# A change to a kernel

A Trainium2 kernel in raw Bass. Each change is traced through the code before it is run; then its result is given, and at the end why.

## The inputs

The reference program's inputs, by name, type and shape:

~~~text
x: float32 [128, 64, 256]
cond_256: float32 [128, 64]
L0_cond_weight: float32 [256]
L0_cond_bias: float32 [256]
L0_cond_lin_w: float32 [256, 64]
L0_cond_lin_b: float32 [256]
L1_cond_attn_gamma_w: float32 [256, 64]
L1_cond_attn_beta_w: float32 [256, 64]
L1_cond_W_q: float32 [256, 256]
L1_cond_W_k: float32 [256, 256]
L1_cond_W_v: float32 [256, 256]
L1_cond_W_o: float32 [256, 256]
L1_cond_attn_alpha_w: float32 [256, 64]
L1_cond_ffn_gamma_w: float32 [256, 64]
L1_cond_ffn_beta_w: float32 [256, 64]
L1_cond_gate_w: float32 [1024, 256]
L1_cond_hidden_w: float32 [1024, 256]
L1_cond_out_w: float32 [256, 1024]
L1_cond_out_b: float32 [256]
L1_cond_ffn_alpha_w: float32 [256, 64]
~~~

## The kernel

This version passes the check below. Parts that the changes do not touch are left out, as marked.

~~~python
from contextlib import ExitStack
import concourse.bass as bass
from concourse import mybir
ALU = mybir.AluOpType
ACT = mybir.ActivationFunctionType
F32 = mybir.dt.float32
F32R = mybir.dt.float32r
AX_X = mybir.AxisListType.X
P = 128
BATCH, SEQ, D = 128, 64, 256
HEADS, DH, HID, COND = 16, 16, 1024, 64
TOKENS = BATCH * SEQ
KT = D // P
HT = HID // P
BLK = 512
TILES = BLK // P
NBLK = TOKENS // BLK
PART = BLK // 2
PSEQ = PART // SEQ
NPART = 2 * NBLK
HALF = P // 2
NC = 4
VW = 2 * DH
SCALE = (HEADS / D) ** 0.5
LN_EPS, RMS_EPS = 1e-5, 1e-6
SHIFT, A_GAMMA, A_BETA, A_ALPHA, F_GAMMA, F_BETA, F_ALPHA = range(7)
WQ, WK, WV, WO = range(4)
LN_W, LN_B, LIN_B, OUT_B = range(4)
RES = 5
FFN_AT = 12
FIRST_SLOT = -8
FFN_STEPS = 4 * NPART
LAST_SLOT = FFN_AT + FFN_STEPS + 2
WCHUNK = 12
SPLITS = {-4: (0, 1), -3: (2,), -2: (3,), 0: (4,), 1: (5,), 2: (6,), 3: (7,), 4: (8,), 5: (9,), 6: (10,), 7: (11,)}
OUT_W_AT = -1
QUAD = 32
def conditioned_block(nc, x, cond_t, mod_w, feat_vecs, attn_w, gate_w, hidden_w, out_w, identity, head_mask, out_t):
    with ExitStack() as ctx:
        def sb(name, shape, dt=F32):
            return ctx.enter_context(nc.sbuf_tensor(name, shape, dt))
        def sem(name):
            return ctx.enter_context(nc.semaphore(name))
        psum = ctx.enter_context(nc.psum_tensor("psum", [P, 8, BLK], F32))
        bank = [psum[:, i] for i in range(8)]
        gate_bank, hidden_bank, y_bank = bank[0], bank[1], bank[2]
        turn_bank, norm_bank, work = bank[0], bank[1], bank[7]
        score_bank = bank[3:7]
        scores = psum[:, 3:7, 0:2 * SEQ].rearrange("p r (a k) -> p r a k", k=SEQ)
        attended_t = psum[:, 3:7, 2 * SEQ:4 * SEQ].rearrange("p s (h t) -> p h s t", h=2)
        mod = sb("mod", [P, 7, KT, BATCH])
        vecs = sb("vecs", [P, 4, KT])
        w_sq = sb("w_sq", [P, KT])
        ident = sb("ident", [P, P])
        mean_col = sb("mean_col", [P, 1])
        minus_half = sb("minus_half", [P, TILES])
        mask = sb("mask", [P, 4])
        pair = sb("pair", [P, 2])
        shift_vec = sb("shift_vec", [P, KT])
        scaled_bias = sb("scaled_bias", [P, KT])
        w_hi = sb("w_hi", [P, 4, KT, D], F32R)
        w_lo = sb("w_lo", [P, 4, KT, D], F32R)
# ... lines 63 to 75 left out
        xn_lo = sb("xn_lo", [P, KT, PART], F32R)
        q_heads = sb("q_heads", [P, 2, KT, PSEQ, SEQ])
        w_raw = sb("w_raw", [P, 4 * KT * D])
        k_heads = sb("k_heads", [P, 2, KT, PSEQ, 2 * SEQ])
        v_diag = sb("v_diag", [P, 2, PSEQ, 2 * NC, VW])
        least = [sb(f"least{i}", [P, 8]) for i in range(2)]
        row_sum = [sb(f"row_sum{i}", [P, 8]) for i in range(2)]
        inv_sum = [sb(f"inv_sum{i}", [P, 8]) for i in range(2)]
        probs = [sb(f"probs{i}", [P, 8 * SEQ]) for i in range(2)]
        probsT = [sb(f"probsT{i}", [P, NC * P]) for i in range(2)]
        att_hi = sb("att_hi", [P, 2, PART], F32R)
        att_lo = sb("att_lo", [P, 2, PART], F32R)
# ... lines 88 to 100 left out
        mod_stage = k_heads[0:COND].rearrange("p a b c d -> p (a b c d)")
        cond_sb = probs[0]
        loaded, mod_loaded, attn_loaded = sem("loaded"), sem("mod_loaded"), sem("attn_loaded")
        half_loaded, rest_loaded = sem("half_loaded"), sem("rest_loaded")
# ... lines 105 to 117 left out
        k_mm, k_out, q_mm, q_out, v_mm, v_out = (sem("k_mm"), sem("k_out"), sem("q_mm"), sem("q_out"),
                                                 sem("v_mm"), sem("v_out"))
        scored, least_made = sem("scored"), sem("least_made")
        scores_read, exp_made = sem("scores_read"), sem("exp_made")
        sum_made, inv_sum_made, probs_made = sem("sum_made"), sem("inv_sum_made"), sem("probs_made")
        probs_turned, probsT_out, attended = sem("probs_turned"), sem("probsT_out"), sem("attended")
        att_hi_made, att_lo_made, wo_mm = sem("att_hi_made"), sem("att_lo_made"), sem("wo_mm")
# ... lines 125 to 131 left out
        def is_part(m):
            return 0 <= m < NPART
        def is_seq(g):
            return 0 <= g < BATCH
        def is_step(f):
            return 0 <= f < FFN_STEPS
        def wide(g):
            return g < FFN_AT and g % 2 == 0
        def is_group(grp):
            return is_part(grp + 2) or is_part(grp - 2)
        def norm_step(s):
            return 3 if s == -2 else 2 if s == -1 else s % PSEQ
        def norm_cols(grp, n):
            return slice(0 if is_part(grp + 2) else 2 * n, 4 * n if is_part(grp - 2) else 2 * n)
        def part_mod(row, m):
            return mod[:, row, :, m * PSEQ:(m + 1) * PSEQ].unsqueeze(3).broadcast_to([P, KT, PSEQ, SEQ])
        def kt_mod(row, kt, m):
            return mod[:, row, kt, m * PSEQ:(m + 1) * PSEQ].unsqueeze(2).broadcast_to([P, PSEQ, SEQ])
        def by_seq(ap):
            return ap.rearrange("p (s t) -> p s t", t=SEQ)
        def kt_by_seq(ap):
            return ap.rearrange("p k (s t) -> p k s t", t=SEQ)
        def res_part(m):
            return x_res[:, m // 2 % RES, :, m % 2 * PART:(m % 2 + 1) * PART]
        def proj_bank(w, m):
            return y_bank if m == 0 and w in (WQ, WV) else work
        def by_kt(ap):
            return ap.rearrange("p (k c) -> p k c", k=KT)
        def mod_bank(i, width):
            return bank[(0, 2, 3, 4)[i // 4]][:, i % 4 * P:i % 4 * P + width]
        def split_cols(w, i):
            return w[:, i].rearrange("p k d -> p (k d)")
        def raw_weight(i):
            return w_raw[:, i * KT * D:(i + 1) * KT * D]
        def ffn_cols(w, c):
            return w[:].rearrange("p w c -> p (w c)")[:, c * BLK:(c + 1) * BLK]
        def raw_cols(c):
            return ffn_raw[c // 4 % 2][:, c % 4 * BLK:(c % 4 + 1) * BLK]
        @block.sync
        def _(sp):
            def load_x(b):
                sp.dma_start(xin[b % 2][:], x[b * BLK:(b + 1) * BLK, :].rearrange("(t p) d -> p t d", p=P)
                             ).then_inc(x_loaded[b % 2], 16)
            def load_half(i):
                sp.dma_start(xin[0][:, 2 * i:2 * i + 2], x[i * PART:(i + 1) * PART, :].rearrange("(t p) d -> p t d", p=P)
                             ).then_inc(half_loaded if i == 0 else x_loaded[0], 16)
            def load_mod(first, last, signal):
                sp.dma_start(mod_stage[:, first * D:last * D].rearrange("p (w d) -> p w d", d=D),
                             mod_w[first:last].rearrange("w c d -> c w d")).then_inc(signal, 16)
            def store(m):
                sp.wait_ge(y_made, m + 1)
                sp.dma_start(out_t.rearrange("(k p) c -> p k c", p=P)[:, :, m * PART:(m + 1) * PART], res_part(m)
                             ).then_inc(stored[m // 2 % RES], 16)
            sp.dma_start(cond_sb[0:COND, 0:BATCH], cond_t).then_inc(mod_loaded, 16)
            load_mod(SHIFT, A_BETA, mod_loaded)
            load_half(0)
            sp.dma_start(ident[:], identity).then_inc(loaded, 16)
            sp.dma_start(vecs[:], feat_vecs).then_inc(loaded, 16)
            sp.dma_start(mask[:], head_mask).then_inc(loaded, 16)
# ... lines 191 to 212 left out
        def _(pe):
            def three_pass(out, stat_hi, stat_lo, mov_hi, mov_lo, first, last):
                pe.matmul(out, stat_hi, mov_hi, start=first, stop=False)
                pe.matmul(out, stat_hi, mov_lo, start=False, stop=False)
                return pe.matmul(out, stat_lo, mov_hi, start=False, stop=last)
            def modulation(first, rows):
                for i in range(first * KT, (first + rows) * KT):
                    row, kt = i // KT, i % KT
                    mm = pe.matmul(mod_bank(i, P), mod_stage[:, row * D + kt * P:row * D + (kt + 1) * P],
                                   cond_sb[0:COND, 0:BATCH], start=True, stop=True)
                mm.then_inc(mod_mm, 1)
            def norm_bank_read(j, grp):
                if j == 0 and is_part(grp + 2):
                    pe.wait_ge(res_made, 2 * (grp + 2) + 2)
                if j == 1 and is_group(grp):
                    pe.wait_ge(ms_out, grp + 3)
                if j == 2 and is_part(grp + 2):
                    pe.wait_ge(scaled_a, grp + 3)
                if j == 2 and is_part(grp - 2):
                    pe.wait_ge(scaled_f, grp - 1)
            def norm_bank_free(s):
                norm_bank_read(norm_step(s - 1), (s - 1) // PSEQ)
                if s - FFN_AT >= 1:
                    pe.wait_ge(prod_made, min(s - FFN_AT, FFN_STEPS))
            def turn_x(m):
                pe.wait_ge(x_normed, m + 1)
                for i in range(2):
                    for kt in range(KT):
                        mm = pe.transpose(norm_bank[:, kt * PART + i * P:kt * PART + (i + 1) * P],
                                          xin[m // 2 % 2][:, m % 2 * 2 + i, kt * P:(kt + 1) * P], ident[:])
                mm.then_inc(x_turned, 1)
            def mean_squares(grp):
                if is_part(grp + 2):
                    pe.wait_ge(sq_sum_a, grp + 3)
                    for i in range(2):
                        mm = pe.matmul(norm_bank[:, i:i + 1], square_sum_a[:, i * P:(i + 1) * P], mean_col[:],
                                       start=True, stop=True)
                if is_part(grp - 2):
                    pe.wait_ge(sq_sum_f, grp - 1)
                    for i in range(2):
                        mm = pe.matmul(norm_bank[:, 2 + i:3 + i], square_sum_f[:, i * P:(i + 1) * P], mean_col[:],
                                       start=True, stop=True)
                mm.then_inc(ms_mm, 1)
            def spread_inverses(grp):
                pe.wait_ge(inv_made, grp + 3)
                cols = norm_cols(grp, 1)
                for i in range(cols.start, cols.stop):
                    mm = pe.transpose(norm_bank[:, i * P:(i + 1) * P], mean_sq[:, i:i + 1].broadcast_to([P, P]),
                                      ident[:])
                mm.then_inc(inv_spread, 1)
            def project(w, m):
                out = proj_bank(w, m)
                for mt in range(KT):
                    for kt in range(KT):
                        mm = three_pass(out[:, mt * PART:(mt + 1) * PART], w_hi[:, w, kt, mt * P:(mt + 1) * P],
                                        w_lo[:, w, kt, mt * P:(mt + 1) * P], xn_hi[:, kt], xn_lo[:, kt],
                                        kt == 0, kt == KT - 1)
                return mm
            def keys(m):
                if m == 0:
# ... lines 273 to 281 left out
            def queries(m):
                if m >= 1:
                    pe.wait_ge(k_out, m + 1)
                project(WQ, m).then_inc(q_mm, 1)
            def values(m):
                pe.wait_ge(q_out, m + 1)
                for t in range(2):
                    tok = slice(t * P, (t + 1) * P)
                    for kt in range(KT):
                        mm = three_pass(proj_bank(WV, m)[:, t * D:(t + 1) * D], xn_hi[:, kt, tok], xn_lo[:, kt, tok],
                                        w_hi[:, WV, kt], w_lo[:, WV, kt], kt == 0, kt == KT - 1)
                mm.then_inc(v_mm, 1)
            def attention_out(m):
                pe.wait_ge(att_lo_made, m + 1)
                pe.wait_ge(v_out, min(m + 3, NPART))
                if m + 3 > NPART:
                    pe.wait_ge(gated_a_made, m)
                for mt in range(KT):
                    for hh in range(2):
                        mm = three_pass(work[:, mt * PART:(mt + 1) * PART], w_hi[:, WO, hh, mt * P:(mt + 1) * P],
                                        w_lo[:, WO, hh, mt * P:(mt + 1) * P], att_hi[:, hh], att_lo[:, hh],
                                        hh == 0, hh == 1)
                mm.then_inc(wo_mm, 1)
            def score_banks_free(s):
                if is_seq(s - 1):
                    pe.wait_ge(scores_read, s)
                if s % PSEQ == 3 and is_part(s // PSEQ - 1):
                    pe.wait_ge(att_lo_made, s // PSEQ)
            def score(g):
                m, j = g // PSEQ, g % PSEQ
                if j == 0:
                    pe.wait_ge(q_out, m + 1)
                if g == 0:
                    pe.wait_ge(mod_out, 4)
                for kt in range(KT):
                    for r in range(4):
                        rows = slice(r * QUAD, (r + 1) * QUAD)
                        mm = pe.matmul(score_bank[r][kt * SEQ:(kt + 1) * SEQ, 0:2 * SEQ], q_heads[rows, m % 2, kt, j],
                                       k_heads[rows, m % 2, kt, j], start=True, stop=True)
                mm.then_inc(scored, 1)
            def turn_probs(g):
                pe.wait_ge(probs_made, g + 1)
                if g >= 1:
                    pe.wait_ge(probsT_out, g)
                if g + 2 - FFN_AT >= 1:
                    pe.wait_ge(act_made, g + 2 - FFN_AT)
                for r in range(4):
                    mm = pe.transpose(turn_bank[:, r * P:(r + 1) * P], probs[g % 2][:, r * P:(r + 1) * P], ident[:])
                mm.then_inc(probs_turned, 1)
            def times_values(g):
                m, j = g // PSEQ, g % PSEQ
                if j == 0:
                    pe.wait_ge(v_out, m + 1)
                pe.wait_ge(probsT_out, g + 1)
                for hh in range(2):
                    for c in range(NC):
                        at = (2 * hh + c % 2) * P + c // 2 * SEQ
                        mm = pe.matmul(score_bank[j][c * VW:(c + 1) * VW, (2 + hh) * SEQ:(3 + hh) * SEQ],
                                       v_diag[:, m % 2, j, 2 * c + hh], probsT[g % 2][:, at:at + SEQ],
                                       start=True, stop=True)
                mm.then_inc(attended, 1)
            def up(out, which, t, m):
                for kt in range(KT):
                    cols = slice(kt * HID + t * P, kt * HID + (t + 1) * P)
                    mm = three_pass(out, ffn_hi[:, which, cols], ffn_lo[:, which, cols], xf_hi[m % 2][:, kt],
                                    xf_lo[m % 2][:, kt], kt == 0, kt == KT - 1)
                return mm
            def gate(f):
                m, q = f // PSEQ, f % PSEQ
                if f == 0:
                    pe.wait_ge(ffn_lo_made, WCHUNK)
                if q == 0:
                    pe.wait_ge(lo_f, m + 1)
                if f >= 1:
                    pe.wait_ge(act_made, f)
                if is_seq(f + FFN_AT - 2):
                    pe.wait_ge(probsT_out, f + FFN_AT - 1)
                for u in range(2):
                    mm = up(gate_bank[:, u * PART:(u + 1) * PART], 0, 2 * q + u, m)
                mm.then_inc(gate_mm, 1)
            def hidden(f):
                m, q = f // PSEQ, f % PSEQ
                if f >= 1:
                    pe.wait_ge(prod_made, f)
                norm_bank_read(norm_step(f + FFN_AT), (f + FFN_AT) // PSEQ)
                for u in range(2):
                    mm = up(hidden_bank[:, u * PART:(u + 1) * PART], 1, 2 * q + u, m)
                mm.then_inc(hidden_mm, 1)
            def down(f):
                m, q = f // PSEQ, f % PSEQ
# ... lines 372 to 376 left out
                for mt in range(KT):
                    for u in range(2):
# ... lines 379 to 382 left out
                        if q == 0 and mt == 0 and u == 0:
                            pe.matmul(by_kt(y_bank), ffn_hi[:, 2, cols],
                                      prod_hi[f % 2][:].rearrange("p (b c) -> p b c", b=3)[:, 0:3:2],
                                      start=True, stop=False)
                        else:
                            pe.matmul(out, ffn_hi[:, 2, cols], hi, start=False, stop=False)
                        pe.matmul(out, ffn_hi[:, 2, cols], prod_lo[f % 2][:, tok], start=False, stop=False)
                        mm = pe.matmul(out, ffn_lo[:, 2, cols], hi, start=False,
                                       stop=q == 3 and mt == KT - 1 and u == 1)
                mm.then_inc(out_mm, 1)
            pe.wait_ge(mod_loaded, 16 * 2)
            modulation(SHIFT, 2)
            pe.wait_ge(loaded, 16 * 3)
            pe.wait_ge(consts_set, 1)
            for s in range(FIRST_SLOT, LAST_SLOT):
                grp, j, f = s // PSEQ, s % PSEQ, s - FFN_AT
                if is_seq(s - 2):
                    turn_probs(s - 2)
                score_banks_free(s)
                if is_seq(s - 3):
                    times_values(s - 3)
                if is_seq(s):
                    score(s)
                norm_bank_free(s)
                if j == 0 and is_part(grp + 2):
                    turn_x(grp + 2)
                if norm_step(s) == 1 and is_group(grp) and s >= 0:
                    mean_squares(grp)
                if norm_step(s) == 2 and is_group(grp) and s >= -4:
                    spread_inverses(grp)
                if s == FIRST_SLOT + 1:
                    mean_squares(grp)
                if s == FIRST_SLOT + 2:
                    spread_inverses(grp)
                if s == FIRST_SLOT + 1:
                    pe.wait_ge(rest_loaded, 16)
                    modulation(A_BETA, 2)
                if s == FIRST_SLOT + 2:
                    modulation(F_GAMMA, 3)
                if s == 0:
                    values(0)
                if j == 0 and is_part(grp + 1):
                    keys(grp + 1)
                if j == 1 and is_part(grp + 1):
                    queries(grp + 1)
                if s == FIRST_SLOT + 5:
                    mean_squares(grp)
                if j == 2 and 1 <= grp + 1 < NPART:
                    values(grp + 1)
                if j == 3 and is_part(grp - 1):
                    attention_out(grp - 1)
                if is_step(f):
                    gate(f)
                    hidden(f)
                if is_step(f - 1):
                    down(f - 1)
        @block.vector
        def _(dve):
            def token_stats(b, t):
                if t == 0:
                    dve.wait_ge(x_loaded[b % 2], 16 * (b // 2 + 1))
                    if b >= 1:
                        dve.wait_ge(var_made, b + 1)
                op = dve.bn_stats(stats[:, t], xin[b % 2][:, t])
                if t == TILES - 1:
                    op.then_inc(stats_made, 1)
# ... lines 449 to 463 left out
            def half_stats(i):
                dve.wait_ge(half_loaded if i == 0 else x_loaded[0], 16)
                for t in (2 * i, 2 * i + 1):
                    op = dve.bn_stats(stats[:, t], xin[0][:, t])
                op.then_inc(stats_made, 1)
                merge_stats(0, i + 1, slice(2 * i, 2 * i + 2))
            def normalise_half(b, i, no):
                dve.wait_ge(rstd_made, no)
                for t in (2 * i, 2 * i + 1):
                    op = dve.tensor_scalar(xin[b][:, t], xin[b][:, t], mean[b][:, t:t + 1], rstd[b][:, t:t + 1],
                                           ALU.subtract, ALU.mult)
                op.then_inc(x_normed, 1)
            def make_residual(m):
                b = m // 2
                if m == 0:
                    dve.wait_ge(shift_made, 3)
                if b == 3:
                    dve.wait_ge(ffn_lo_made, WCHUNK)
                if m % 2 == 0 and b >= RES:
                    dve.wait_ge(stored[b % RES], 16 * 2 * (b // RES))
                dve.wait_ge(x_turned, m + 1)
                for kt in range(KT):
                    dve.scalar_tensor_tensor(out=by_seq(res_part(m)[:, kt]), in0=by_seq(norm_bank[:, kt * PART:(kt + 1) * PART]),
                                             scalar=w_sq[:, kt:kt + 1], in1=kt_mod(SHIFT, kt, m),
                                             op0=ALU.mult, op1=ALU.add).then_inc(res_made, 1)
            def find_least(g):
                dve.wait_ge(scored, g + 1)
                if g >= 2:
                    dve.wait_ge(scores_read, g - 1)
                dve.tensor_reduce(least[g % 2][:].rearrange("p (r a) -> p r a", r=4), scores, AX_X, ALU.min
                                  ).then_inc(least_made, 1)
            def centre(g):
                dve.wait_ge(least_made, g + 1)
                if g >= 2:
                    dve.wait_ge(probs_turned, g - 1)
                dve.tensor_tensor(probs[g % 2][:].rearrange("p (r a k) -> p r a k", r=4, k=SEQ), scores,
                                  least[g % 2][:].rearrange("p (r a) -> p r a", r=4).unsqueeze(3)
                                  .broadcast_to([P, 4, 2, SEQ]), ALU.subtract).then_inc(scores_read, 1)
            def invert_sums(g):
                if wide(g):
                    dve.wait_ge(exp_made, sum(wide(i) for i in range(g + 1)))
                else:
                    dve.wait_ge(scores_read, g + 1)
                dve.tensor_reduce(row_sum[g % 2][:], probs[g % 2][:].rearrange("p (h k) -> p h k", k=SEQ), AX_X,
                                  ALU.add).then_inc(sum_made, 1)
                dve.wait_ge(sum_made, g + 1)
                if g >= 2:
                    dve.wait_ge(probs_made, g - 1)
                dve.reciprocal(inv_sum[g % 2][:], row_sum[g % 2][:]).then_inc(inv_sum_made, 1)
            def attended_lo(m):
                dve.wait_ge(att_hi_made, m + 1)
                dve.tensor_tensor(kt_by_seq(att_lo[:]), attended_t, kt_by_seq(att_hi[:].bitcast(F32)), ALU.subtract
                                  ).then_inc(att_lo_made, 1)
            def gate_attention(m):
                if m == 0:
                    dve.wait_ge(mod_out, 4)
                dve.wait_ge(wo_mm, m + 1)
                if m >= 1:
                    dve.wait_ge(resid_made, m)
                dve.tensor_tensor(kt_by_seq(gated_a[:]), kt_by_seq(by_kt(work)), part_mod(A_ALPHA, m), ALU.mult
                                  ).then_inc(gated_a_made, 1)
            def mean_squares_out(grp):
                dve.wait_ge(ms_mm, grp + 3)
                if grp >= -1:
                    dve.wait_ge(inv_spread, grp + 2)
                cols = norm_cols(grp, 1)
                dve.tensor_scalar(mean_sq[:, cols], norm_bank[:, cols], RMS_EPS, None, ALU.add).then_inc(ms_out, 1)
            def scale_by_rms(normed, first):
                return dve.tensor_tensor(normed[:], normed[:],
                                         norm_bank[:, first:first + PART].unsqueeze(1).broadcast_to([P, KT, PART]),
                                         ALU.mult)
            def scale_a(m):
                dve.wait_ge(inv_spread, m + 1)
                dve.wait_ge(gamma_a, m + 1)
                scale_by_rms(normed_a, 0).then_inc(scaled_a, 1)
            def scale_f(m):
                dve.wait_ge(inv_spread, m + 5)
                dve.wait_ge(gamma_f, m + 1)
                scale_by_rms(normed_f, PART).then_inc(scaled_f, 1)
            def ffn_split_lo(m):
                dve.wait_ge(hi_f, m + 1)
                dve.tensor_tensor(xf_lo[m % 2][:], normed_f[:], xf_hi[m % 2][:].bitcast(F32), ALU.subtract
                                  ).then_inc(lo_f, 1)
            def activate(f):
                dve.wait_ge(tanh_made, f + 1)
                if f >= 1:
                    dve.wait_ge(prod_made, f)
                dve.scalar_tensor_tensor(out=act_gate, in0=tanh[:], scalar=1.0, in1=gate_bank,
                                         op0=ALU.add, op1=ALU.mult).then_inc(act_made, 1)
            def product(f):
                dve.wait_ge(act_made, f + 1)
                dve.wait_ge(hidden_mm, f + 1)
                if f >= 1:
                    dve.wait_ge(prod_lo_made, f)
                dve.tensor_tensor(prod, hidden_bank, act_gate, ALU.mult).then_inc(prod_made, 1)
            def product_lo(f):
                dve.wait_ge(prod_hi_made, f + 1)
                if f >= 2:
                    dve.wait_ge(out_mm, f - 1)
                dve.tensor_tensor(prod_lo[f % 2][:], prod, prod_hi[f % 2][:, 0:BLK].bitcast(F32), ALU.subtract
                                  ).then_inc(prod_lo_made, 1)
# ... lines 565 to 574 left out
            def split_ffn_weights(c):
                dve.wait_ge(ffn_hi_made, c + 1)
                dve.scalar_tensor_tensor(out=ffn_cols(ffn_lo, c), in0=raw_cols(c), scalar=1.0 if c < 8 else 0.5,
                                         in1=ffn_cols(ffn_hi, c).bitcast(F32), op0=ALU.mult, op1=ALU.subtract
                                         ).then_inc(ffn_lo_made, 1)
            def split_attention_weights(w):
                dve.wait_ge(w_hi_made, w + 1)
                dve.tensor_tensor(split_cols(w_lo, w), raw_weight(w), split_cols(w_hi, w).bitcast(F32), ALU.subtract
                                  ).then_inc(w_lo_made, 1)
# ... lines 584 to 590 left out
            normalise_half(0, 0, 1)
            dve.wait_ge(shift_made, 2)
            dve.wait_ge(mod_out, 1)
            for kt in range(KT):
                op = dve.tensor_scalar(mod[:, SHIFT, kt], mod[:, SHIFT, kt], vecs[:, LN_W, kt:kt + 1],
                                       shift_vec[:, kt:kt + 1], ALU.mult, ALU.add)
            op.then_inc(shift_made, 1)
            half_stats(1)
            for s in range(FIRST_SLOT, LAST_SLOT):
                grp, j, f = s // PSEQ, s % PSEQ, s - FFN_AT
                if is_step(f - 1):
                    product_lo(f - 1)
                if is_seq(s):
                    find_least(s)
                    if wide(s):
                        centre(s)
                if j == 0 and is_part(grp + 2):
                    make_residual(grp + 2)
                if j == 1 and is_group(grp):
                    mean_squares_out(grp)
                if norm_step(s) == 2 and is_part(grp + 2):
                    scale_a(grp + 2)
                if j == 2 and is_part(grp - 1):
                    attended_lo(grp - 1)
                if j == 2 and is_part(grp - 2):
                    scale_f(grp - 2)
                if j == 1 and is_part(grp - 4):
                    gate_ffn(grp - 4)
# ... lines 619 to 636 left out
                if is_step(f):
                    activate(f)
                if is_seq(s):
                    invert_sums(s)
                if is_step(f):
# ... lines 642 to 649 left out
        def _(act):
            def square_a(m):
                act.wait_ge(res_made, 2 * m + 2)
                if m >= 1:
                    act.wait_ge(sq_sum_a, m)
                act.activation(squares_a[:], res_part(m), ACT.Square).then_inc(squared_a, 1)
            def square_f(m):
                act.wait_ge(resid_made, m + 1)
                if m >= 1:
                    act.wait_ge(sq_sum_f, m)
                act.activation(squares_f[:], res_part(m), ACT.Square).then_inc(squared_f, 1)
            def split_hi_a(m):
                act.wait_ge(xn_a, m + 1)
                if m >= 1:
                    act.wait_ge(v_mm, m)
                act.activation(xn_hi[:], normed_a[:], ACT.Copy).then_inc(hi_a, 1)
            def split_hi_f(m):
                act.wait_ge(xn_f, m + 1)
                if m >= 2:
                    act.wait_ge(hidden_mm, PSEQ * (m - 1))
                act.activation(xf_hi[m % 2][:], normed_f[:], ACT.Copy).then_inc(hi_f, 1)
            def keys_out(m):
                act.wait_ge(k_mm, m + 1)
                if m >= 2:
                    act.wait_ge(scored, PSEQ * (m - 1))
                for a in range(2):
                    op = act.activation(k_heads[:, m % 2, :, :, a * SEQ:(a + 1) * SEQ], kt_by_seq(by_kt(work)),
                                        ACT.Copy, scale=pair[:, a:a + 1])
                op.then_inc(k_out, 1)
            def queries_out(m):
                act.wait_ge(q_mm, m + 1)
                if m >= 2:
                    act.wait_ge(scored, PSEQ * (m - 1))
                act.activation(q_heads[:, m % 2].rearrange("p k s t -> p (k s t)"), proj_bank(WQ, m), ACT.Copy, scale=-SCALE
                               ).then_inc(q_out, 1)
            def values_out(m):
# ... lines 686 to 688 left out
                for s in range(2):
                    for ho in range(2):
                        src = proj_bank(WV, m)[s * HALF:(s + 1) * HALF].rearrange("p (t c w) -> p t c w", t=2, w=VW)
                        dst = v_diag[ho * HALF:(ho + 1) * HALF, m % 2].rearrange("p (t s) c w -> p t s c w", s=2)
                        op = act.activation(dst[:, :, s, :, ho * DH:(ho + 1) * DH],
                                            src[:, :, :, ho * DH:(ho + 1) * DH], ACT.Copy)
                op.then_inc(v_out, 1)
            def exponentials(g):
                if wide(g):
                    act.wait_ge(scores_read, g + 1)
                    act.activation(probs[g % 2][:], probs[g % 2][:], ACT.Exp, scale=-1.0).then_inc(exp_made, 1)
                    return
                act.wait_ge(least_made, g + 1)
                if g % PSEQ == 2 and is_part(g // PSEQ - 1):
                    act.wait_ge(att_lo_made, g // PSEQ)
                if g >= 2:
                    act.wait_ge(probs_turned, g - 1)
                for h in range(8):
                    op = act.activation(probs[g % 2][:, h * SEQ:(h + 1) * SEQ], scores[:, h // 2, h % 2], ACT.Exp,
                                        bias=least[g % 2][:, h:h + 1], scale=-1.0)
                op.then_inc(scores_read, 1)
            def probs_out(g):
                act.wait_ge(probs_turned, g + 1)
                if g >= 2:
                    act.wait_ge(attended, g - 1)
                act.activation(probsT[g % 2][:], turn_bank, ACT.Copy).then_inc(probsT_out, 1)
            def attended_hi(m):
                g = PSEQ * (m + 1) + 2
                act.wait_ge(attended, PSEQ * (m + 1))
                if is_seq(g):
                    act.wait_ge(scores_read if wide(g) else least_made, g + 1)
                if m >= 1:
                    act.wait_ge(wo_mm, m)
                act.activation(kt_by_seq(att_hi[:]), attended_t, ACT.Copy).then_inc(att_hi_made, 1)
            def half_tanh(f):
                act.wait_ge(gate_mm, f + 1)
                if f >= 1:
                    act.wait_ge(act_made, f)
                act.activation(tanh[:], gate_bank, ACT.Tanh, scale=0.5).then_inc(tanh_made, 1)
            def product_hi(f):
                act.wait_ge(prod_made, f + 1)
                if f >= 2:
                    act.wait_ge(out_mm, f - 1)
                act.activation(prod_hi[f % 2][:, 0:BLK], prod, ACT.Copy).then_inc(prod_hi_made, 1)
            def split_ffn_weights(c):
                if c % 8 == 0:
                    act.wait_ge(ffn_loaded, 32 + 2 * c)
                act.activation(ffn_cols(ffn_hi, c), raw_cols(c), ACT.Copy,
                               scale=1.0 if c < 8 else 0.5).then_inc(ffn_hi_made, 1)
            def mod_rows(rows, first):
                width = (rows.stop - rows.start) * KT * P
                act.activation(mod[:, rows].rearrange("p w k s -> p (w k s)"), mod_bank(first, width), ACT.Copy
                               ).then_inc(mod_out, 1)
            def split_attention_weights():
                act.wait_ge(attn_loaded, 16)
                for w in (WQ, WK, WV, WO):
                    act.activation(split_cols(w_hi, w), raw_weight(w), ACT.Copy).then_inc(w_hi_made, 1)
            act.wait_ge(consts_set, 1)
            act.activation(probsT[0][:, 0:1], mean_col[:], ACT.Tanh)
            act.wait_ge(loaded, 16 * 3)
            act.wait_ge(mod_mm, 1)
            for kt in range(KT):
                op = act.activation(mod[:, SHIFT, kt], mod_bank(kt, P), ACT.Tanh, bias=vecs[:, LIN_B, kt:kt + 1])
            op.then_inc(mod_out, 1)
            mod_rows(slice(A_GAMMA, A_GAMMA + 1), 2)
            act.wait_ge(v_cleared, 1)
            act.activation(prod_hi[0][:, BLK:], v_diag[:].rearrange("p a s c w -> p (a s c w)")[:, 0:PART], ACT.Copy
                           ).then_inc(zeros_made, 1)
            act.wait_ge(pairs_made, 1)
            for s in range(FIRST_SLOT, LAST_SLOT):
                grp, j, f = s // PSEQ, s % PSEQ, s - FFN_AT
                if is_seq(s - 2):
                    probs_out(s - 2)
                if s == 0:
                    split_hi_a(1)
                if j == 0 and is_part(grp - 2):
                    square_f(grp - 2)
                if j == 0 and is_part(grp + 2):
                    square_a(grp + 2)
                if s == FIRST_SLOT:
                    split_attention_weights()
                    act.wait_ge(mod_mm, 2)
                    mod_rows(slice(A_BETA, A_ALPHA + 1), 4)
                if j == 2 and is_part(grp - 1):
                    attended_hi(grp - 1)
                if j == 3 and is_part(grp + 2) and s != -1:
                    split_hi_a(grp + 2)
                if j == 3 and is_part(grp - 2):
                    split_hi_f(grp - 2)
                if s == FIRST_SLOT + 3:
                    act.wait_ge(mod_mm, 3)
                    act.activation(mod[:, F_GAMMA:F_BETA + 1].rearrange("p w k s -> p (w k s)"),
                                   mod_bank(8, 4 * P), ACT.Copy)
                    mod_rows(slice(F_ALPHA, F_ALPHA + 1), 12)
                if is_seq(s):
                    exponentials(s)
                if is_step(f):
# ... lines 786 to 803 left out
        def _(pool):
            def token_rstd(b):
                pool.wait_ge(var_made, b + 2)
                pool.tensor_tensor(rstd[b % 2][:], rstd[b % 2][:], minus_half[:], ALU.pow).then_inc(rstd_made, 1)
            def half_rstd(i):
                tiles = slice(2 * i, 2 * i + 2)
                pool.wait_ge(var_made, i + 1)
                pool.tensor_tensor(rstd[0][:, tiles], rstd[0][:, tiles], minus_half[:, tiles], ALU.pow
                                   ).then_inc(rstd_made, 1)
            def inverse_rms(grp):
                pool.wait_ge(ms_out, grp + 3)
                cols = norm_cols(grp, 1)
                pool.tensor_tensor(mean_sq[:, cols], mean_sq[:, cols], minus_half[:, cols], ALU.pow
                                   ).then_inc(inv_made, 1)
            def sum_squares_a(m):
                pool.wait_ge(squared_a, m + 1)
                if m >= 1:
                    pool.wait_ge(ms_mm, m)
                pool.tensor_tensor(square_sum_a[:], squares_a[:, 0], squares_a[:, 1], ALU.add).then_inc(sq_sum_a, 1)
            def sum_squares_f(m):
                pool.wait_ge(squared_f, m + 1)
                if m >= 1:
                    pool.wait_ge(ms_mm, m + 4)
                pool.tensor_tensor(square_sum_f[:], squares_f[:, 0], squares_f[:, 1], ALU.add).then_inc(sq_sum_f, 1)
# ... lines 828 to 835 left out
            def apply_beta_a(m):
                if m == 0:
                    pool.wait_ge(mod_out, 3)
                pool.wait_ge(scaled_a, m + 1)
                pool.tensor_tensor(kt_by_seq(normed_a[:]), kt_by_seq(normed_a[:]), part_mod(A_BETA, m), ALU.add
                                   ).then_inc(xn_a, 1)
            def split_lo_a(m):
                pool.wait_ge(hi_a, m + 1)
                pool.tensor_tensor(xn_lo[:], normed_a[:], xn_hi[:].bitcast(F32), ALU.subtract).then_inc(lo_a, 1)
# ... lines 845 to 852 left out
            def apply_beta_f(m):
                pool.wait_ge(scaled_f, m + 1)
                pool.tensor_tensor(kt_by_seq(normed_f[:]), kt_by_seq(normed_f[:]), part_mod(F_BETA, m), ALU.add
                                   ).then_inc(xn_f, 1)
            def normalise_tokens(b, t):
                if t == 0:
                    pool.wait_ge(rstd_made, b + 2)
                op = pool.tensor_scalar(xin[b % 2][:, t], xin[b % 2][:, t], mean[b % 2][:, t:t + 1],
                                        rstd[b % 2][:, t:t + 1], ALU.subtract, ALU.mult)
                if t % 2 == 1:
                    op.then_inc(x_normed, 1)
            def normalise_probs(g):
                pool.wait_ge(inv_sum_made, g + 1)
                by_head = probs[g % 2][:].rearrange("p (h k) -> p h k", k=SEQ)
                pool.tensor_tensor(by_head, by_head, inv_sum[g % 2][:].unsqueeze(2).broadcast_to([P, 8, SEQ]), ALU.mult
                                   ).then_inc(probs_made, 1)
            def add_attention(m):
                pool.wait_ge(gated_a_made, m + 1)
                pool.tensor_tensor(res_part(m), res_part(m), gated_a[:], ALU.add).then_inc(resid_made, 1)
            def add_ffn(m):
                pool.wait_ge(gated_f_made, m + 1)
                pool.tensor_tensor(res_part(m), res_part(m), gated_f, ALU.add).then_inc(y_made, 1)
            pool.memset(mean_col[:], 1.0 / D)
            pool.memset(minus_half[:], -0.5).then_inc(consts_set, 1)
            pool.memset(v_diag[:], 0.0).then_inc(v_cleared, 1)
            pool.wait_ge(consts_set, 1)
            half_rstd(0)
            for s in range(FIRST_SLOT, LAST_SLOT):
                grp, j, f = s // PSEQ, s % PSEQ, s - FFN_AT
                if is_seq(s - 1):
                    normalise_probs(s - 1)
                if s == 0:
                    split_lo_a(1)
                if j == 0 and is_part(grp - 2):
                    sum_squares_f(grp - 2)
                if j == 0 and is_part(grp + 2):
                    sum_squares_a(grp + 2)
                    if s == FIRST_SLOT:
                        half_rstd(1)
                    apply_gamma_a(grp + 2)
                if j == 0 and is_part(grp - 2):
                    apply_gamma_f(grp - 2)
                if j == 1 and is_group(grp):
                    inverse_rms(grp)
                if j == 2 and is_part(grp - 2):
                    apply_beta_f(grp - 2)
                if norm_step(s) == 2 and is_part(grp + 2):
                    apply_beta_a(grp + 2)
                if j == 3 and is_part(grp + 2) and s != -1:
                    split_lo_a(grp + 2)
                if j == 0 and grp % 2 == 1 and 1 <= (grp + 3) // 2 < NBLK:
                    token_rstd((grp + 3) // 2)
                if grp % 2 == 1 and 2 <= (grp + 3) // 2 < NBLK:
                    normalise_tokens((grp + 3) // 2, j)
                if j == 3 and is_part(grp - 1):
                    add_attention(grp - 1)
                if j == 1 and is_part(grp - 4):
                    add_ffn(grp - 4)
def kernel(**inputs):
    import numpy as np
    import concourse.bacc as bacc
    from concourse import mybir as mb
    from concourse.bass_utils import run_bass_kernel_spmd
    a = {k: np.asarray(v) for k, v in inputs.items()}
    f = {k[len("L1_cond_"):]: v for k, v in a.items() if k.startswith("L1_cond_")}
    by_partition = lambda v: v.reshape(KT, P).T
    split_heads = lambda w: w.reshape(2, 2, 2, 2, DH, D)
    wv = split_heads(f["W_v"]).transpose(0, 2, 1, 3, 4, 5).reshape(D, D)
    wo = split_heads(f["W_o"].T).transpose(1, 0, 2, 3, 4, 5).reshape(D, D)
    mod_rows = [a["L0_cond_lin_w"], f["attn_gamma_w"], f["attn_beta_w"], f["attn_alpha_w"],
                f["ffn_gamma_w"], f["ffn_beta_w"], f["ffn_alpha_w"]]
    features = np.arange(P)
    arrays = {
        "x": a["x"].reshape(TOKENS, D),
        "cond_t": a["cond_256"].T,
        "mod_w": np.stack([w.T for w in mod_rows]),
        "feat_vecs": np.stack([by_partition(v) for v in
                               (a["L0_cond_weight"], a["L0_cond_bias"], a["L0_cond_lin_b"], f["out_b"])], axis=1),
        "attn_w": np.stack([f["W_q"].T, f["W_k"].T, wv.T, wo]),
        "gate_w": f["gate_w"].T,
        "hidden_w": f["hidden_w"].T,
        "out_w": f["out_w"].T,
        "identity": np.eye(P, dtype=np.float32),
        "head_mask": (features[:, None] % HALF // DH == np.arange(4)[None, :]).astype(np.float32),
    }
    nc = bacc.Bacc("TRN2", target_bir_lowering=False, num_devices=1)
    args, feeds = [], {}
    for name, v in arrays.items():
        v = np.ascontiguousarray(v)
        feeds[f"{name}_dram"] = v
        args.append(nc.dram_tensor(f"{name}_dram", v.shape, mb.dt.from_np(v.dtype), kind="ExternalInput").ap())
    args.append(nc.dram_tensor("out_t_dram", (D, TOKENS), F32, kind="ExternalOutput").ap())
    conditioned_block(nc, *args)
    r = run_bass_kernel_spmd(nc, [feeds], core_ids=[0])
    got = r.results[0]["out_t_dram"]
    return np.ascontiguousarray(got.T).reshape(BATCH, SEQ, D)
~~~

## The check

Each version is built for the chip and then run in the instruction-level simulator with its race detector on. The run must end, and the outputs must be finite and agree with the reference within bounds. A version can fail by a data race, a semaphore race, a deadlock, NaN or inf, wrong values, a read of memory that it has not written, or a refusal by the build. The simulator fills memory that was never written with NaN and refuses most reads of bytes that still belong to an earlier tile.

## Change 1, to the kernel above

~~~diff
--- before.py
+++ after.py
@@ -46,8 +46,9 @@
         gate_bank, hidden_bank, y_bank = bank[0], bank[1], bank[2]
         turn_bank, norm_bank, work = bank[0], bank[1], bank[7]
         score_bank = bank[3:7]
-        scores = psum[:, 3:7, 0:2 * SEQ].rearrange("p r (a k) -> p r a k", k=SEQ)
-        attended_t = psum[:, 3:7, 2 * SEQ:4 * SEQ].rearrange("p s (h t) -> p h s t", h=2)
+        scores = [psum[:, 3:7, i * P:(i + 1) * P].rearrange("p r (a k) -> p r a k", k=SEQ) for i in range(2)]
+        attended_t = psum[:, 3:7, 2 * P:3 * P].rearrange("p s (h t) -> p h s t", h=2)
+        odd_turned = psum[:, 3:7, 3 * P:4 * P]
         mod = sb("mod", [P, 7, KT, BATCH])
         vecs = sb("vecs", [P, 4, KT])
         w_sq = sb("w_sq", [P, KT])
@@ -305,8 +306,10 @@
             def score_banks_free(s):
                 if is_seq(s - 1):
                     pe.wait_ge(scores_read, s)
-                if s % PSEQ == 3 and is_part(s // PSEQ - 1):
-                    pe.wait_ge(att_lo_made, s // PSEQ)
+                if is_seq(s - 3):
+                    pe.wait_ge(probsT_out, s - 2)
+                if s % PSEQ == 0 and is_part(s // PSEQ - 2):
+                    pe.wait_ge(att_lo_made, s // PSEQ - 1)
             def score(g):
                 m, j = g // PSEQ, g % PSEQ
                 if j == 0:
@@ -316,17 +319,16 @@
                 for kt in range(KT):
                     for r in range(4):
                         rows = slice(r * QUAD, (r + 1) * QUAD)
-                        mm = pe.matmul(score_bank[r][kt * SEQ:(kt + 1) * SEQ, 0:2 * SEQ], q_heads[rows, m % 2, kt, j],
+                        mm = pe.matmul(score_bank[r][kt * SEQ:(kt + 1) * SEQ, g % 2 * P:(g % 2 + 1) * P], q_heads[rows, m % 2, kt, j],
                                        k_heads[rows, m % 2, kt, j], start=True, stop=True)
                 mm.then_inc(scored, 1)
             def turn_probs(g):
                 pe.wait_ge(probs_made, g + 1)
-                if g >= 1:
-                    pe.wait_ge(probsT_out, g)
-                if g + 2 - FFN_AT >= 1:
+                if g % 2 == 0 and g + 2 - FFN_AT >= 1:
                     pe.wait_ge(act_made, g + 2 - FFN_AT)
                 for r in range(4):
-                    mm = pe.transpose(turn_bank[:, r * P:(r + 1) * P], probs[g % 2][:, r * P:(r + 1) * P], ident[:])
+                    out = turn_bank[:, r * P:(r + 1) * P] if g % 2 == 0 else odd_turned[:, r]
+                    mm = pe.transpose(out, probs[g % 2][:, r * P:(r + 1) * P], ident[:])
                 mm.then_inc(probs_turned, 1)
             def times_values(g):
                 m, j = g // PSEQ, g % PSEQ
@@ -336,7 +338,7 @@
                 for hh in range(2):
                     for c in range(NC):
                         at = (2 * hh + c % 2) * P + c // 2 * SEQ
-                        mm = pe.matmul(score_bank[j][c * VW:(c + 1) * VW, (2 + hh) * SEQ:(3 + hh) * SEQ],
+                        mm = pe.matmul(score_bank[j][c * VW:(c + 1) * VW, (4 + hh) * SEQ:(5 + hh) * SEQ],
                                        v_diag[:, m % 2, j, 2 * c + hh], probsT[g % 2][:, at:at + SEQ],
                                        start=True, stop=True)
                 mm.then_inc(attended, 1)
@@ -354,7 +356,7 @@
                     pe.wait_ge(lo_f, m + 1)
                 if f >= 1:
                     pe.wait_ge(act_made, f)
-                if is_seq(f + FFN_AT - 2):
+                if f % 2 == 0 and is_seq(f + FFN_AT - 2):
                     pe.wait_ge(probsT_out, f + FFN_AT - 1)
                 for u in range(2):
                     mm = up(gate_bank[:, u * PART:(u + 1) * PART], 0, 2 * q + u, m)
@@ -396,18 +398,22 @@
             pe.wait_ge(consts_set, 1)
             for s in range(FIRST_SLOT, LAST_SLOT):
                 grp, j, f = s // PSEQ, s % PSEQ, s - FFN_AT
-                if is_seq(s - 2):
-                    turn_probs(s - 2)
-                score_banks_free(s)
-                if is_seq(s - 3):
-                    times_values(s - 3)
-                if is_seq(s):
-                    score(s)
-                norm_bank_free(s)
+                if s % 2 == 0:
+                    if is_seq(s - 2):
+                        turn_probs(s - 2)
+                    score_banks_free(s)
+                    if is_seq(s - 1):
+                        turn_probs(s - 1)
+                    for g in (s - 4, s - 3):
+                        if is_seq(g):
+                            times_values(g)
+                    for g in (s, s + 1):
+                        if is_seq(g):
+                            score(g)
+                if norm_step(s) != 1 or s < 0:
+                    norm_bank_free(s)
                 if j == 0 and is_part(grp + 2):
                     turn_x(grp + 2)
-                if norm_step(s) == 1 and is_group(grp) and s >= 0:
-                    mean_squares(grp)
                 if norm_step(s) == 2 and is_group(grp) and s >= -4:
                     spread_inverses(grp)
                 if s == FIRST_SLOT + 1:
@@ -431,6 +437,9 @@
                     values(grp + 1)
                 if j == 3 and is_part(grp - 1):
                     attention_out(grp - 1)
+                if norm_step(s) == 1 and is_group(grp) and s >= 0:
+                    norm_bank_free(s)
+                    mean_squares(grp)
                 if is_step(f):
                     gate(f)
                     hidden(f)
@@ -487,16 +496,16 @@
                                              scalar=w_sq[:, kt:kt + 1], in1=kt_mod(SHIFT, kt, m),
                                              op0=ALU.mult, op1=ALU.add).then_inc(res_made, 1)
             def find_least(g):
-                dve.wait_ge(scored, g + 1)
+                dve.wait_ge(scored, g + 2 - g % 2)
                 if g >= 2:
                     dve.wait_ge(scores_read, g - 1)
-                dve.tensor_reduce(least[g % 2][:].rearrange("p (r a) -> p r a", r=4), scores, AX_X, ALU.min
+                dve.tensor_reduce(least[g % 2][:].rearrange("p (r a) -> p r a", r=4), scores[g % 2], AX_X, ALU.min
                                   ).then_inc(least_made, 1)
             def centre(g):
                 dve.wait_ge(least_made, g + 1)
                 if g >= 2:
                     dve.wait_ge(probs_turned, g - 1)
-                dve.tensor_tensor(probs[g % 2][:].rearrange("p (r a k) -> p r a k", r=4, k=SEQ), scores,
+                dve.tensor_tensor(probs[g % 2][:].rearrange("p (r a k) -> p r a k", r=4, k=SEQ), scores[g % 2],
                                   least[g % 2][:].rearrange("p (r a) -> p r a", r=4).unsqueeze(3)
                                   .broadcast_to([P, 4, 2, SEQ]), ALU.subtract).then_inc(scores_read, 1)
             def invert_sums(g):
@@ -600,10 +609,12 @@
                 grp, j, f = s // PSEQ, s % PSEQ, s - FFN_AT
                 if is_step(f - 1):
                     product_lo(f - 1)
-                if is_seq(s):
-                    find_least(s)
-                    if wide(s):
-                        centre(s)
+                if s % 2 == 0:
+                    for g in (s, s + 1):
+                        if is_seq(g):
+                            find_least(g)
+                            if wide(g):
+                                centre(g)
                 if j == 0 and is_part(grp + 2):
                     make_residual(grp + 2)
                 if j == 1 and is_group(grp):
@@ -704,19 +715,26 @@
                 if g >= 2:
                     act.wait_ge(probs_turned, g - 1)
                 for h in range(8):
-                    op = act.activation(probs[g % 2][:, h * SEQ:(h + 1) * SEQ], scores[:, h // 2, h % 2], ACT.Exp,
+                    op = act.activation(probs[g % 2][:, h * SEQ:(h + 1) * SEQ], scores[g % 2][:, h // 2, h % 2], ACT.Exp,
                                         bias=least[g % 2][:, h:h + 1], scale=-1.0)
                 op.then_inc(scores_read, 1)
+            def score_minima_found(g):
+                if is_seq(g + 1):
+                    act.wait_ge(least_made, g + 2)
+                    if wide(g) or wide(g + 1):
+                        act.wait_ge(scores_read, g + 1 + wide(g + 1))
             def probs_out(g):
                 act.wait_ge(probs_turned, g + 1)
                 if g >= 2:
                     act.wait_ge(attended, g - 1)
-                act.activation(probsT[g % 2][:], turn_bank, ACT.Copy).then_inc(probsT_out, 1)
+                if g % 2 == 1:
+                    score_minima_found(g + 1)
+                act.activation(probsT[g % 2][:].rearrange("p (r c) -> p r c", r=4),
+                               odd_turned if g % 2 == 1 else turn_bank.rearrange("p (r c) -> p r c", r=4), ACT.Copy
+                               ).then_inc(probsT_out, 1)
             def attended_hi(m):
-                g = PSEQ * (m + 1) + 2
                 act.wait_ge(attended, PSEQ * (m + 1))
-                if is_seq(g):
-                    act.wait_ge(scores_read if wide(g) else least_made, g + 1)
+                score_minima_found(PSEQ * (m + 1) + 2)
                 if m >= 1:
                     act.wait_ge(wo_mm, m)
                 act.activation(kt_by_seq(att_hi[:]), attended_t, ACT.Copy).then_inc(att_hi_made, 1)
@@ -757,7 +775,7 @@
             act.wait_ge(pairs_made, 1)
             for s in range(FIRST_SLOT, LAST_SLOT):
                 grp, j, f = s // PSEQ, s % PSEQ, s - FFN_AT
-                if is_seq(s - 2):
+                if s % 2 == 0 and is_seq(s - 2):
                     probs_out(s - 2)
                 if s == 0:
                     split_hi_a(1)
@@ -769,6 +787,8 @@
                     split_attention_weights()
                     act.wait_ge(mod_mm, 2)
                     mod_rows(slice(A_BETA, A_ALPHA + 1), 4)
+                if s % 2 == 0 and is_seq(s - 1):
+                    probs_out(s - 1)
                 if j == 2 and is_part(grp - 1):
                     attended_hi(grp - 1)
                 if j == 3 and is_part(grp + 2) and s != -1:
@@ -879,7 +899,7 @@
             half_rstd(0)
             for s in range(FIRST_SLOT, LAST_SLOT):
                 grp, j, f = s // PSEQ, s % PSEQ, s - FFN_AT
-                if is_seq(s - 1):
+                if s % 2 == 1 and is_seq(s - 1):
                     normalise_probs(s - 1)
                 if s == 0:
                     split_lo_a(1)
@@ -908,6 +928,8 @@
                     add_attention(grp - 1)
                 if j == 1 and is_part(grp - 4):
                     add_ffn(grp - 4)
+                if s % 2 == 1 and is_seq(s):
+                    normalise_probs(s)
 def kernel(**inputs):
     import numpy as np
     import concourse.bacc as bacc
~~~

### Trace

1. Hunks in order.
- Layout: `scores` becomes two column sets of banks 3-6 (0-127 even, 128-255 odd); `attended_t` stays at columns 256-383; `odd_turned` takes 384-511.
- `score_banks_free`: adds `probsT_out >= s-2`; moves the `att_lo_made` wait to `s % PSEQ == 0`.
- `score`: output columns by parity.
- `turn_probs`: odd g goes to `odd_turned`; the `probsT_out` wait goes; `act_made` is for even g only.
- `times_values`: column arithmetic renamed, same bytes. `gate`: `probsT_out` wait only for even f.
- PE loop: attention work in pairs at even s; `mean_squares` moves after `attention_out`.
- DVE: `find_least` waits for both scores; minima of s and s+1 are both taken in slot s.
- ACT: `score_minima_found`; `probs_out` takes either source; both are placed in even slots.
- Pool: `normalise_probs(s-1)` and `(s)` in odd slots.

2. Bounds and operands. Columns 4*128 = 512 fp32 fill one 2 KiB bank exactly. `(4+hh)*64` to `(5+hh)*64` is 256-383, which matches `attended_t`. Transposes write 128 fp32 columns of one bank; ACT reads PSUM as [P,4,128]. The Trainium skill's PSUM page allows ACT and DVE to read PSUM. Every column set is written before its read.

3. Does `turn_probs` lose cover for bank 0? At s=4 it writes g=2 over g=0's transposes. It waits `probs_made >= 3`; that follows `exponentials(2)`, which ACT issues after `probs_out(0)` in slot 2, and ACT is strict FIFO by the skill's PSUM page. At s=14, `act_made >= 2` covers the gate of f=1, and `gate(0)` at s=12 waited `probsT_out >= 11`. At s=128 the wait is `act_made >= 116`. Odd gates meet no new transpose in bank 0, and wait `act_made >= f`. Covered.

4. PE writes to banks 3-6 at even s. `scores_read >= s` puts `exponentials(s-1)` and the earlier reads by ACT behind. At s=8, `att_lo_made >= 1` covers `attended_lo(0)` of slot 6; at s=128, `>= 31`. At s=130, `probsT_out >= 128` protects the last `probs_out(127)` before `times_values(126)`. These PE writes are closed.

5. `probs_out(s-1)` reads banks that PE writes again in the same slot. `score_minima_found(s)` waits `least_made >= s+2`, and `find_least(s+1)` waits `scored >= s+2`, so both scores are complete. For g=127 the call returns without a wait, since sequence 129 is absent; `act.wait_ge(attended, g - 1)` gives 126, which covers `times_values(124)` and `(125)` of slot 128. Safe.

6. Buffers. `probsT[0]`: `probs_out(s-2)` waits `attended >= s-3`, so `times_values(s-4)` has finished. `probs`: `exponentials(s+1)` waits `probs_turned >= s`. `least`: `find_least(s+1)` waits `scores_read >= s`. `inv_sum`: `probs_made >= g-1`. No overwrite is found.

7. Deadlock. ACT in slot s waits for minima, minima wait for scores, and scores wait for `probs_made >= s` (Pool slot s-1), `scores_read >= s` (slot s-1) and `probsT_out >= s-2` (slot s-2). `probs_out(s-2)` waits for `times_values(s-4)`, which PE reaches without any slot-s output of ACT. `mean_squares` now follows `queries`, whose `k_out` does not need `ms_mm` by the printed lines. `keys` is partly left out and not judged. No cycle appears.

8. Semaphore order of `scores_read`. `centre(0)`=1, `exponentials(1)`=2, `centre(2)`=3: `score(2)` waits 2, so DVE and ACT increments are chained. At the handover, `centre(10)`=11, `exponentials(11)`=12, `exponentials(12)`=13. Ordered.

9. Reads of one bank by DVE and ACT. The skill's PSUM page counts two different engines on one bank and quadrant as a collision, reads against reads included. `find_least(s+1)` against `exponentials(s)`: for s >= 2 ACT has already waited `least_made >= s+2` in `probs_out(s-1)`; at s=0 the exponential is wide and reads SBUF. `attended_hi(0)` at s=6 waits `least_made >= 8` and `scores_read >= 7`, so both minima and `centre(6)` are past.

10. `attended_lo` (DVE, banks 3-6) against the following exponentials (ACT, banks 3-6). For non-wide g with `g % PSEQ == 2` the line `act.wait_ge(att_lo_made, g // PSEQ)` orders it: g=14 waits 3, g=126 waits 31. For wide g=6 and g=10 `exponentials` returns before that line, so the first PSUM reader is g=7 or g=11.

11. g=7: its waits are `least_made >= 8` and `probs_turned >= 6`. Formerly `find_least(7)` sat in DVE slot 7, behind `attended_lo(0)` of slot 6, so `least_made >= 8` ordered the pair. Now `find_least(7)` opens slot 6, before `attended_lo(0)`. Does another ACT wait replace it? `split_hi_a(3)` in slot 7 waits `xn_a >= 4`, which leads to `scale_a(3)`; DVE issues that before `attended_lo(0)`, so it proves nothing. `v_mm >= 3` comes from PE's `values(2)`, which has no `att_lo_made` behind it. `split_hi_f(-1)` does not run. ACT lines 786-803 and part of `values_out` are left out and are not guessed at.

12. g=11 differs: `split_hi_f(0)` in slot 11 waits `xn_f >= 1`, hence `scale_f(0)`, which DVE issues after `attended_lo(1)`. It is ordered. Only g=7 is open: columns 128-255 by ACT, columns 256-383 by DVE, the same four banks and all quadrants.

13. Weighing. Writes, buffers and waits otherwise hold. The open pair is two reads. Typical timing separates them, because `apply_beta_a(3)` and `split_hi_a(3)` fall between `scale_a(3)` and `exponentials(7)` while `attended_lo(0)` follows `scale_a(3)` directly. A detector that judges by order would still report a bank conflict; one that judges by overlap in time, or ignores paired reads, would not. The forecast is a PSUM bank conflict between `attended_lo(0)` and `exponentials(7)`, with a substantial chance of a pass.

Verdict before the run: it fails with a data race (chance of passing: 47 in 100).

### Result

The version failed with a data race.

~~~text
PsumBankConflict: PSUM bank conflict (core 0): Activation READ(psum) and the earlier DVE READ(psum) both use PSUM bank 3, partitions 0-31, and nothing orders them: the earlier instruction is DVE instruction #109 and engine Activation is only synchronized with DVE instructions through #108.
Prior Instruction I-11224 : DVE TensorTensor wait:S[att_hi_made]>=1 out=[dt.float32r@att_lo_set:[[512, 128], [1, 512]]] in=[dt.float32@psum_set+1792:[[4096, 128], [64, 2], [512, 4], [1, 64]], dt.float32@att_hi_set:[[512, 128], [1, 512]]] op=AluOpType.subtract  update:S[att_lo_made]++1
Current Instruction I-14566 : ACT Activation wait:S[probs_turned]>=6 out=[dt.float32@probs1_set:[[512, 128], [1, 64]]] in=[dt.float32@psum_set+1664:[[4096, 128], [1, 64]], dt.float32@least1_set:[[8, 128], [1, 1]], -1, 0] func=ActivationFunctionType.Exp 
~~~

## Trying a fix

Step 11 found this fault: `attended_lo(0)` is the DVE read at psum+1792 (`att_hi_made` 1), `exponentials(7)` the ACT read at +1664 (`probs_turned` 6), unordered on bank 3. ACT must wait for `att_lo_made` 1 there, since wide g=6 returns early.

~~~diff
--- before.py
+++ after.py
@@ -711,5 +711,5 @@
                     return
                 act.wait_ge(least_made, g + 1)
-                if g % PSEQ == 2 and is_part(g // PSEQ - 1):
+                if g % PSEQ >= 2 and is_part(g // PSEQ - 1):
                     act.wait_ge(att_lo_made, g // PSEQ)
                 if g >= 2:
~~~

For g=7 the line now waits for `att_lo_made` 1, and for g=11 for 2, directly before the first score read by ACT. No cycle follows: `attended_lo(m)` needs `attended_hi(m)`, which ACT issues in the slot before. For later odd g the wait repeats one already met. `probs_out(7)` is ordered through PE's own `att_lo_made` wait in slot 8. The remaining risk is a later fault in the FFN slots or in left-out lines that this early stop hid; a pass is more likely. Chance of passing: 82 in 100.

The patched version passed the check.

The pass confirms the missing order and shows no second fault in the simulator; the patched version was not run on a chip. The patch cures the fault: the wait is new order at g=7, while at g=11 and at g=15, 19 and so on it repeats an order already held. It gives up the overlap of `attended_lo(0)` with `exponentials(7)` and no part of the change.

## Why change 1 failed

The rule is in the Trainium skill's PSUM page: two different engines on one bank and quadrant at once collide, reads against reads included, whatever the columns. If the two reads overlap on a chip, the error is raised and the data may be wrong; whether they overlap there is not run.

Before the change, `find_least(7)` stood in DVE slot 7, after `attended_lo(0)` of slot 6, so the wait for `least_made` ordered them.

The trace in hindsight. Steps 10 and 11 decided it, and both hold: the wide return at g=6, then `least_made >= 8` reached before `attended_lo(0)`.

Step 1 is false in two places. `attended_t` does not stay at columns 256-383: it moves there from columns 128-255 (`2 * SEQ:4 * SEQ`). The output columns of `times_values` move with it, from `(2 + hh) * SEQ` to `(4 + hh) * SEQ`, so they are not the same bytes. Neither slip bears on the verdict, since the later steps use the new columns.

The result settles step 13's doubt: the detector judges by order and counts paired reads. Step 11 left ACT lines 786-803 and part of `values_out` open; the message shows that no wait there orders the pair. Step 7 left `keys` unjudged; the patched version ran to its end in the simulator without a deadlock.

To carry over. When a producer is moved earlier on its engine, list every access between its old and new place that its semaphore used to order for another engine, and check early returns that skip the explicit wait, PSUM reads against reads included.
